# A change to a kernel

A Trainium2 kernel in raw Bass. Each change is traced through the code before it is run; then its result is given, and at the end why.

## The inputs

From the reference program:

~~~python
kernel_name = 'mk_seq_preln_d2_jaxref_r8_dc6c08'
~~~

The reference program's inputs, by name, type and shape:

~~~text
L0_attn_x: float32 [4, 1024, 128]
L0_attn_Wq: float32 [1024, 128]
L0_attn_Wk: float32 [1024, 128]
L0_attn_Wv: float32 [1024, 128]
L0_attn_Wa: float32 [1024, 128]
L0_attn_ba: float32 [1024]
L0_attn_Wb: float32 [16, 128]
L0_attn_bb: float32 [16]
L0_attn_Wg: float32 [1024, 128]
L0_attn_Wo: float32 [128, 1024]
L0_attn_qcw: float32 [1024, 1, 4]
L0_attn_qcb: float32 [1024]
L0_attn_kcw: float32 [1024, 1, 4]
L0_attn_kcb: float32 [1024]
L0_attn_vcw: float32 [1024, 1, 4]
L0_attn_vcb: float32 [1024]
L0_attn_ln_w: float32 [64]
L0_attn_ln_b: float32 [64]
L0_ffn_gate_w: float32 [8, 128]
L0_ffn_gate_b: float32 [8]
L0_ffn_w1: float32 [8, 128, 512]
L0_ffn_b1: float32 [8, 512]
L0_ffn_w2: float32 [8, 512, 128]
L0_ffn_b2: float32 [8, 128]
L1_attn_w_qkv: float32 [384, 128]
L1_attn_w_out: float32 [128, 128]
L1_attn_b_out: float32 [128]
L1_ffn_wqkv: float32 [2, 128, 1536]
L1_ffn_q_scale: float32 [2, 64]
L1_ffn_k_scale: float32 [2, 64]
L1_ffn_wo: float32 [2, 512, 128]
L1_ffn_ln_g: float32 [2, 128]
L1_ffn_ln_b: float32 [2, 128]
L1_ffn_w1: float32 [2, 128, 682]
L1_ffn_b1: float32 [2, 682]
L1_ffn_w2: float32 [2, 341, 128]
L1_ffn_b2: float32 [2, 128]
~~~

## The kernel

This version passes the check below. Parts that the changes do not touch are left out, as marked.

~~~python
from contextlib import ExitStack
import numpy as np
import concourse.bass as bass
from concourse import mybir
F32 = mybir.dt.float32
ALU = mybir.AluOpType
ACT = mybir.ActivationFunctionType
AX = mybir.AxisListType
P = 128
NB, T, D = 4, 1024, 128
NT = NB * T
TPB = T // P
NTILE = NT // P
BANK = 512
# ... lines 15 to 21 left out
    def at(self, key=0):
        if self.counter.counting:
            assert key not in self.value, key
            self.counter.total += self.step
            self.value[key] = self.counter.total
        return self.sem, self.step
class Waits:
    def __init__(self, engine, counting):
        self.engine, self.counting, self.seen = engine, counting, {}
    def wait_ge(self, signal, key=0):
        if self.counting:
            return
        v = signal.value[key]
        if self.seen.get(signal.sem, 0) < v:
            self.seen[signal.sem] = v
            self.engine.wait_ge(signal.sem, v)
class Counting:
    def then_inc(self, sem, step):
        return self
# ... lines 41 to 45 left out
class Core:
    def __init__(self, nc, ctx):
        self.nc, self.ctx = nc, ctx
        self.banks = ctx.enter_context(nc.psum_tensor("banks", [P, 8 * BANK], F32))
# ... lines 50 to 64 left out
    def bank(self, n, k=1):
        return self.banks[:, n * BANK:(n + k) * BANK]
    def sb(self, ctx, name, shape):
        return ctx.enter_context(self.nc.sbuf_tensor(name, shape, F32))
# ... lines 69 to 75 left out
    e.tensor_scalar(y.bitcast(I32), x.bitcast(I32), 1, None, ALU.arith_shift_right).then_inc(*s.at((key, "half")))
# ... lines 77 to 85 left out
class Norm:
# ... lines 87 to 114 left out
    def act_root(self, e, q, b, eps):
        gs = slice(b * TPB, (b + 1) * TPB)
        q.wait_ge(self.s_mv, gs.stop - 1)
        e.activation(self.var[:, gs], self.mv[:, gs, 1], ACT.Sqrt, bias=eps[:, 0:1]).then_inc(*self.s_deviation.at(b))
# ... lines 119 to 128 left out
class Transposed:
    def __init__(self, c, ctx, name, src, dst, norm, affine=None):
        self.c, self.src, self.dst, self.norm, self.affine = c, src, dst, norm, affine
        self.xn = [c.sb(ctx, f"{name}_xn{i}", [P, 4, D]) for i in range(2)]
        self.s_row, self.s_full, self.s_done = (c.sem(f"s_cols_{n}") for n in ("row", "turned", "done"))
# ... lines 134 to 140 left out
        bank = self.c.bank(n % 2)
# ... lines 142 to 147 left out
    def empty(self, e, q, n):
# ... lines 149 to 152 left out
        else:
            e.activation(out, self.c.bank(n % 2), ACT.Copy).then_inc(*self.s_done.at(n))
# ... lines 155 to 167 left out
SEG, CK = 32, 16
NSEG, NCK = T // SEG, SEG // CK
# ... lines 170 to 177 left out
class DeltaSetup:
# ... lines 179 to 204 left out
    def sync(self, e, q):
# ... lines 206 to 218 left out
        for n in range(NTILE // 4):
            bi, t0 = divmod(n * BANK, T)
            q.wait_ge(self.s_xnT, n)
            e.dma_start(self.xn_dram[0:P - 1, bi, PAD + t0:PAD + t0 + BANK], self.xnT[n % 2][0:P - 1, :]).then_inc(*self.w_xn[n % 2].at(n))
        for bi in range(NB):
# ... lines 224 to 226 left out
        for n, bias, tap in (("q", "qcb", TAPS - 1), ("k", "kcb", TAPS - 1), ("v", "vcb", TAPS - 1), ("a", "ba", 0)):
            q.wait_ge(self.s_wcopy, (n, 1, tap))
            e.dma_start(a.wT[n][P - 1:P, tap, :], k["L0_attn_" + bias]).then_inc(*self.l_bias.at(n))
# ... lines 230 to 255 left out
        n, half, j = self.scalings[i]
# ... lines 257 to 263 left out
        n, half, j = self.order[o]
# ... lines 265 to 287 left out
        rows = slice(32 * (n // 2), 32 * (n // 2) + 32)
# ... lines 289 to 309 left out
    def act_rows(self, e, q, n):
# ... lines 311 to 314 left out
        e.activation(self.xnT[n % 2][:], self.c.bank(n % 2), ACT.Copy).then_inc(*self.s_xnT.at(n))
    def act_block(self, e, q, o):
        n, half, j = self.order[o]
# ... lines 318 to 324 left out
    def scalar(self, e, q):
        c, a = self.c, self.a
        q.wait_ge(self.s_wb)
        e.activation(a.wbT[:], c.bank(4)[:, 0:32], ACT.Copy).then_inc(*self.s_wb_copy.at())
# ... lines 329 to 331 left out
        for n in range(groups):
# ... lines 333 to 335 left out
            e.activation(a.beta[rows, part], c.bank(2 + n % 2)[rows, :], ACT.Sigmoid,
                         bias=self.bb[rows, 0:1]).then_inc(*self.s_beta.at(n))
# ... lines 338 to 344 left out
        e.activation(a.beta8[:], a.beta[:], ACT.Copy, scale=1 / 8).then_inc(*self.s_beta8.at())
# ... lines 346 to 352 left out
class DeltaRule:
    def __init__(self, c, k, x_in, x1, xn_dram, decays, cst, fill, nseg=NSEG):
        self.fill = fill
        self.c, self.x_in, self.x1, self.xn_dram, self.decays, self.cst, self.nseg = c, x_in, x1, xn_dram, decays, cst, nseg
# ... lines 357 to 389 left out
        self.s_full, self.s_p, self.s_u, self.s_carried = sig("full"), sig("p"), sig("u"), sig("carried")
        self.s_evac, self.s_squared, self.s_root, self.s_state = sig("evac"), sig("squared"), sig("root"), sig("state")
        self.s_gwhole, self.s_half = sig("gwhole"), sig("half")
# ... lines 393 to 395 left out
        self.s_p2, self.s_prep, self.s_step, self.s_wt, self.s_st, self.s_o = (
            sig(n) for n in ("p2", "prep", "step", "wt", "st", "o"))
        self.s_a2, self.s_vt, self.s_g2, self.s_moment, self.s_centred, self.s_recip, self.s_turn, self.s_add = (
            sig(n) for n in ("a2", "vt", "g2", "moment", "centred", "recip", "turn", "add"))
        self.ring, self.slot = [], {}
        self.s_gh = sig("gh")
        self.s_gx, self.s_wm, self.s_x, self.s_xt, self.s_mid, self.s_cross = (sig(n) for n in ("gx", "wm", "x", "xt", "mid", "cross"))
        self.gbank = c.bank(2).rearrange("p (t z j) -> p t z j", z=2, j=CK)
# ... lines 404 to 413 left out
    def ubank(self, n):
        return self.c.bank((6, 7, 2, 3)[n])
    def take(self, q, key):
        n = self.slot.setdefault(key, len(self.slot))
# ... lines 418 to 424 stand in the diff
    def pe_project(self, e, q, n, s, half):
        b = self.take(q, (n, s, half))
        xs = self.xseg[s % 4]
        q.wait_ge(self.l_seg[s % 4], s)
        taps = TAPS if n in CONV else 1
        for m in range(4):
            ct = 4 * half + m
            for j in range(taps):
                off = j if taps > 1 else PAD
                t = e.matmul(b[:, m * SW:(m + 1) * SW].rearrange("p (b t) -> p b t", b=NB), self.wT[n][:, j, ct * P:(ct + 1) * P],
                             xs[:, :, off:off + SEG], start=(j == 0), stop=(j == taps - 1))
        t.then_inc(*self.s_full.at((n, s, half)))
    def pe_project_rows(self, e, q, n, s, half):
        b = self.take(q, (n, s, half))
        xs, part = self.xseg[s % 4], slice(half * BANK, half * BANK + BANK)
        taps = TAPS if n in CONV else 1
        q.wait_ge(self.l_seg[s % 4], s)
        for j in range(taps):
            off = j if taps > 1 else PAD
            for bi in range(NB):
                t = e.matmul(b[bi * SEG:(bi + 1) * SEG, :], xs[:, bi, off:off + SEG], self.wT[n][:, j, part], start=(j == 0),
                             stop=(j == taps - 1))
        t.then_inc(*self.s_full.at((n, s, half)))
    def pe_gram(self, e, q, s, par):
        b = self.take(q, ("gram", s, par))
        kq, ps = self.kq[s % 2], slice(par * DK, (par + 1) * DK)
        q.wait_ge(self.s_evac, ("k", s, 1))
        q.wait_ge(self.s_evac, ("q", s, 1))
# ... lines 453 to 457 left out
        t.then_inc(*self.s_full.at(("gram", s, par)))
    def pe_time_rows(self, e, q, s, half):
        b = self.take(q, ("rows", s, half))
        kq = self.kq[s % 2]
        q.wait_ge(self.s_evac, ("k", s, 1))
# ... lines 463 to 466 left out
        t.then_inc(*self.s_full.at(("rows", s, half)))
    def pe_turn(self, e, q, s, half):
# ... lines 469 to 473 left out
        t.then_inc(*self.s_full.at(("turn", s, half)))
    def pe_moment(self, e, q, s, which):
        b = self.c.bank(4)
        if s + 1 < self.nseg:
            q.wait_ge(self.s_p2, (s + 1, 1))
# ... lines 479 to 484 left out
        for m in range(8):
            t = e.matmul(b[:, 0:P], self.cst["row_mean"][:], of[:, 4 * m:4 * m + 4, :].rearrange("p i t -> p (i t)"),
                         start=(m == 0), stop=(m == 7))
        t.then_inc(*self.s_full.at((which, s)))
    def pe_gate(self, e, q, s, half):
# ... lines 490 to 497 stand in the diff
        for ct in range(NCT):
            t = e.matmul(b[:, 0:D], self.y[:, ct, :], self.woT[:, ct, :],
                         start=(ct == 0), stop=(ct == NCT - 1))
        t.then_inc(*self.s_full.at(("out", s)))
    def pe_P(self, e, q, s, ch):
        kq, pb = self.kq[s % 2], self.c.bank(4, 2)
        js = slice(ch * CK, (ch + 1) * CK)
        if ch:
            q.wait_ge(self.s_p2, (s, 0))
        elif s == 0:
            q.wait_ge(self.s_zeroed, 1)
        else:
# ... lines 510 to 517 stand in the diff
            for ct in range(NCT):
                for bi in (pair, pair + 1):
                    for par in range(2):
                        ps, at = slice(par * DK, (par + 1) * DK), par * BANK + ct * DK
                        t = e.matmul(pb[bi * SEG:(bi + 1) * SEG, at:at + DK], kq[ps, ct * NB + bi, js].rearrange("p t z -> p (t z)"),
                                     self.ST[ps, bi * NCT + ct, :], start=True, stop=True)
# ... lines 524 to 530 stand in the diff
        for ct in range(NCT):
            for par in range(2):
                x, at = 16 * par + 2 * ct, par * BANK + ct * DK
                for bi in range(NB):
                    rows = slice(bi * SEG, (bi + 1) * SEG)
                    t = e.matmul(xb[rows, at:at + DK], G[rows, :, :, 8 * par + ct].rearrange("p z t -> p (z t)"),
                                 self.Wt[rows, x:x + 2, :].rearrange("p h i -> p (h i)"), start=True, stop=True)
        t.then_inc(*self.s_x.at((s, n)))
# ... lines 539 to 548 left out
    def pe_U(self, e, q, s):
        q.wait_ge(self.s_evac, ("rows", s, 1))
        q.wait_ge(self.s_wt, s)
        for pair in range(0, NB, 2):
# ... lines 553 to 556 left out
            for ct in range(NCT):
                for bi in (pair, pair + 1):
                    rows = slice(bi * SEG, (bi + 1) * SEG)
                    for par in range(2):
                        k0, x = ct * P + par * DK, 16 * par + 2 * ct
                        t = e.matmul(self.ubank(bi)[par * DK:(par + 1) * DK, ct * DK:(ct + 1) * DK], self.Kt[rows, k0:k0 + DK],
# ... lines 563 to 565 left out
    def tensor(self, e, q):
        for n in "kq":
            for half in range(2):
                self.pe_project(e, q, n, 0, half)
        for half in range(2):
# ... lines 571 to 615 stand in the diff
                self.pe_moment(e, q, s, "dev")
            if s >= 0:
                for n in range(2):
                    self.pe_turn(e, q, s, n)
                self.pe_gate(e, q, s, 0)
                self.pe_gate(e, q, s, 1)
                self.pe_out(e, q, s)
    def act_project(self, e, q, n, s, half):
        b = self.held((n, s, half))
        q.wait_ge(self.s_full, (n, s, half))
        if s >= 2:
            q.wait_ge(self.s_p, (s - 2, 1))
        e.activation(self.kq[s % 2][:, half * R // 2:(half + 1) * R // 2, :, "kq".index(n)], b.rearrange("p (r t) -> p r t", t=SEG),
                     ACT.Silu).then_inc(*self.s_evac.at((n, s, half)))
    def act_project_rows(self, e, q, n, s, half):
        q.wait_ge(self.s_full, (n, s, half))
        if n == "v":
            q.wait_ge(self.s_a2, s)
        elif s:
            q.wait_ge(self.s_vt, s - 1)
# ... lines 636 to 659 stand in the diff
        if n:
            q.wait_ge(self.s_x, (s, 0))
        elif s:
            q.wait_ge(self.s_x, (s - 1, 2))
        e.activation(self.Gx[:], self.G1[:], ACT.Identity, scale=rows_of[:, n // 2:n // 2 + 1],
                     bias=rows_of[:, 3:4]).then_inc(*self.s_gx.at((s, n)))
    def act_time_rows(self, e, q, s, half):
        key = ("rows", s, half)
        q.wait_ge(self.s_full, key)
        if s:
            q.wait_ge(self.s_u, (s - 1, 3))
        e.activation(self.Kt[:, half * BANK:(half + 1) * BANK], self.held(key), ACT.Copy, scale=1 / 8).then_inc(*self.s_evac.at(key))
# ... lines 672 to 682 left out
    def act_gram_bank(self, e, q, g):
# ... lines 684 to 691 left out
        e.activation(self.gbank[:, :, 1, :], self.g2[:, 1, :, js], ACT.Copy).then_inc(*self.s_gbank.at(g))
    def act_out(self, e, q, s):
        key = ("out", s)
        q.wait_ge(self.s_full, key)
        if s:
            q.wait_ge(self.s_add, s - 1)
        e.activation(self.orow[:], self.c.bank(5)[:, 0:D], ACT.Copy).then_inc(*self.s_evac.at(key))
    def act_root(self, e, q, s):
        q.wait_ge(self.s_moment, ("dev", s))
        q.wait_ge(self.s_centred, s)
        e.activation(self.mom[:], self.var[:], ACT.Sqrt, bias=self.c.eps[:, 0:1]).then_inc(*self.s_root.at(s))
    def act_state(self, e, q, s):
        for n in range(2):
            q.wait_ge(self.s_u, (s, 1))
            e.activation(self.ST[:, 8 * n:8 * n + 8, :].rearrange("p r v -> p (r v)"), self.ubank(n),
                         ACT.Copy).then_inc(*self.s_state.at((s, n)))
    def act_square(self, e, q, s):
        q.wait_ge(self.s_centred, s)
        if s:
            q.wait_ge(self.s_full, ("turn", s - 1, 1))
        e.activation(self.o1[:], self.o2[s % 2][:], ACT.Square).then_inc(*self.s_squared.at(s))
    def act_affine(self, e, q, s, half):
        key = ("turn", s, half)
        q.wait_ge(self.s_full, key)
        if s:
            q.wait_ge(self.s_y, (s - 1, half))
        for m in range(4):
            ct = 4 * half + m
            t = e.activation(self.oT[:, ct, :], self.held(key)[:, m * P:(m + 1) * P], ACT.Identity, scale=self.lnw[:, ct:ct + 1],
                             bias=self.lnb[:, ct:ct + 1])
        t.then_inc(*self.s_evac.at(key))
    def act_gate(self, e, q, s, half):
        cc = slice(4 * half, 4 * half + 4)
        q.wait_ge(self.s_full, ("g", s, half))
        if s:
            q.wait_ge(self.s_y, (s - 1, half))
        e.activation(self.og[:, cc, :].rearrange("p c t -> p (c t)"), self.held(("g", s, half)),
                     ACT.Sigmoid).then_inc(*self.s_evac.at(("g", s, half)))
    def scalar(self, e, q):
        for n in "kq":
            for half in range(2):
# ... lines 733 to 783 stand in the diff
            if s == self.nseg - 1:
                self.act_square(e, q, s)
                self.act_root(e, q, s)
            if s >= 0:
# ... lines 788 to 791 left out
                self.act_out(e, q, s)
# ... lines 793 to 797 left out
    def pool_add(self, e, q, s):
        q.wait_ge(self.s_evac, ("out", s))
        q.wait_ge(self.l_row, (s, NB - 1))
        e.tensor_tensor(self.xrow[:], self.xrow[:], self.orow[:], ALU.add).then_inc(*self.s_add.at(s))
    def pool_history(self, e, q, s, t):
        lo = t // QK * QK
        at = self.a2[s % 2][:, :, t:t + 1].broadcast_to([P, 32, t - lo])
# ... lines 805 to 817 left out
    def pool_prepare(self, e, q, s, ch):
        t0 = s * SEG + ch * CK
        quarters = lambda x: x.rearrange("p i (h t) -> p i h t", h=2)
        bc = self.beta8[:, t0:t0 + CK].rearrange("p (o h t) -> p o h t", o=1, h=2).broadcast_to([P, 32, 2, QK])
        dk = quarters(self.dk[:, :, ch * CK:(ch + 1) * CK])
        q.wait_ge(self.s_cum, (s, QK - 1))
        if s:
            q.wait_ge(self.s_rest, (s - 1, "late", 2 * ch + 1))
            q.wait_ge(self.s_mid, (s - 1, 2 * ch, "mul"))
        e.tensor_tensor(dk[:, :, :, 1:], quarters(self.dc[s % 2][:, :, ch * CK:(ch + 1) * CK])[:, :, :, 0:QK - 1],
                        bc[:, :, :, 1:], ALU.mult).then_inc(*self.s_dk.at((s, ch, 0)))
        e.tensor_copy(dk[:, :, :, 0], bc[:, :, :, 0]).then_inc(*self.s_dk.at((s, ch, 1)))
# ... lines 830 to 848 left out
    def pool_next(self, e, q, s, ch):
        both = self.P2[ch][:, :, QK:, :].rearrange("p i t z -> p i (t z)")
        end = ch * CK + QK - 1
        q.wait_ge(self.s_cum, (s, QK - 1))
        q.wait_ge(self.s_rest, (s, "half", "later")) if ch else q.wait_ge(self.s_p2, (s, 0))
# ... lines 854 to 857 left out
    def pool_half(self, e, q, s):
        both = self.P2[1][:].rearrange("p i t z -> p i (t z)")
        q.wait_ge(self.s_p2, (s, 1))
        q.wait_ge(self.s_cum, (s, "last"))
        over = self.last[s % 2][:, 0, :].rearrange("p (i o) -> p i o", o=1).broadcast_to([P, 32, SEG])
        e.tensor_tensor(both, both, over, ALU.mult).then_inc(*self.s_rest.at((s, "half")))
        q.wait_ge(self.s_rest, (s, "half"))
        self.pool_less(e, q, s, 2)
    def pool_from_half(self, e, q, s):
        P2, X = self.P2[1], self.X
        q.wait_ge(self.s_xt, (s, 1))
        e.tensor_tensor(P2[:, :, 0:QK, 1], P2[:, :, 0:QK, 1], X[:, :, CK:CK + QK], ALU.subtract).then_inc(*self.s_rest.at((s, "half", "q")))
        later = P2[:, :, QK:, :]
        e.tensor_tensor(later, later, X[:].rearrange("p i (z t) -> p i t z", z=2)[:, :, QK:, :],
                        ALU.subtract).then_inc(*self.s_rest.at((s, "half", "later")))
    def pool_cross(self, e, q, s, n):
        at = n * QK + HAND
# ... lines 875 to 885 left out
    def pool_query(self, e, q, s, ch):
        of_q, last, n = self.P2[ch][:, :, :, 1], QK - 1, 2 * ch
        q.wait_ge(self.s_xt, (s, n))
        q.wait_ge(self.s_rest, (s, "next", ch))
        e.tensor_tensor(of_q[:, :, QK:], of_q[:, :, QK:], self.X[:, :, CK + QK:], ALU.subtract).then_inc(*self.s_cross.at((s, n, "q")))
        q.wait_ge(self.s_cross, (s, n, "q"))
        e.tensor_tensor(of_q, of_q, self.dc[s % 2][:, :, ch * CK:(ch + 1) * CK], ALU.mult).then_inc(*self.s_cross.at((s, n, "decayed")))
        q.wait_ge(self.s_cross, (s, n, "decayed"))
        e.tensor_tensor(of_q[:, :, last], of_q[:, :, last], self.X[:, :, CK + last], ALU.subtract).then_inc(*self.s_pq.at((s, ch)))
    def pool_gate(self, e, q, s, half):
        cc = slice(4 * half, 4 * half + 4)
        if s:
            q.wait_ge(self.s_full, ("out", s - 1))
        q.wait_ge(self.s_evac, ("g", s, half))
        q.wait_ge(self.s_evac, ("turn", s, half))
        e.tensor_tensor(self.y[:, cc, :], self.oT[:, cc, :], self.og[:, cc, :], ALU.mult).then_inc(*self.s_y.at((s, half)))
    def over_i(self):
        return self.mom[:].rearrange("p (o t) -> p o t", o=1).broadcast_to([P, 32, SEG])
    def pool_centre(self, e, q, s, half):
        part = self.o2[s % 2][:, 16 * half:16 * half + 16, :]
        q.wait_ge(self.s_moment, ("mean", s))
        q.wait_ge(self.s_full, ("mean", s))
        e.tensor_tensor(part, part, self.over_i()[:, 0:16], ALU.subtract).then_inc(*(self.s_centred.at(s) if half else self.s_half.at(s)))
# ... lines 909 to 913 left out
    def pool_cumulate(self, e, q, s, j0, j1):
        of_step = lambda x, j: x[:].rearrange("p i (h t) -> p h i t", t=QK)[:, :, :, j]
        A, dc, last = self.a2[s % 2], self.dc[s % 2], self.last[s % 2]
# ... lines 917 to 926 left out
        if j1 == QK:
# ... lines 928 to 932 left out
            e.tensor_tensor(last[:, 0:NCK, :], of_quarter[:, :, 0], of_quarter[:, :, 1], ALU.mult).then_inc(*self.s_cum.at((s, "last")))
            q.wait_ge(self.s_cum, (s, "last"))
            e.tensor_tensor(last[:, NCK, :], last[:, 0, :], last[:, 1, :], ALU.mult).then_inc(*self.s_cum.at((s, "chunk")))
# ... lines 936 to 940 left out
    def pool_gram_rows(self, e, q, s):
        q.wait_ge(self.s_g2, s)
        for ch in range(NCK):
            v = self.g2[:, 0, :, ch * CK:(ch + 1) * CK]
            bc = self.beta8[:, s * SEG + ch * CK:s * SEG + (ch + 1) * CK].rearrange("p (t o) -> p t o", o=1).broadcast_to([P, CK, CK])
            e.tensor_tensor(v, v, bc, ALU.mult).then_inc(*self.s_bg.at((s, ch, "beta")))
            flat = self.g2[:].rearrange("p z t j -> p z (t j)")
            own = ch * CK + SEG + 1
            q.wait_ge(self.s_bg, (s, ch, "beta"))
            e.memset(flat[:, 0, own:own + (CK - 2) * (SEG + 1) + 1:SEG + 1], 1.0).then_inc(*self.s_bg.at((s, ch, "one")))
            e.memset(flat[:, 1, own - SEG:own - SEG + (CK - 2) * (SEG + 1) + 1:SEG + 1], 0.0).then_inc(*self.s_bg.at((s, ch)))
    def gpsimd(self, e, q):
        self.pool_cumulate(e, q, 0, 0, QK)
        self.pool_prepare(e, q, 0, 0)
# ... lines 955 to 963 stand in the diff
            for n in range(2):
                self.pool_decay(e, q, s, n)
            self.pool_cross(e, q, s, 1)
            self.pool_older(e, q, s, 0)
            self.pool_query(e, q, s, 0)
            self.pool_prepare(e, q, s, 1)
            self.pool_half(e, q, s)
            if older >= 0:
                self.pool_scale(e, q, older)
            for n in range(2, 4):
                self.pool_decay(e, q, s, n)
# ... lines 975 to 1003 stand in the diff
            if s == self.nseg - 1:
                self.pool_centre(e, q, s, 0)
                self.pool_centre(e, q, s, 1)
                self.pool_scale(e, q, s)
            if s >= 0:
                self.pool_gate(e, q, s, 0)
                self.pool_gate(e, q, s, 1)
                self.pool_add(e, q, s)
    def dve_gates(self, e, q, s):
        q.wait_ge(self.s_evac, ("a", s, 1))
# ... lines 1014 to 1019 left out
    def dve_values(self, e, q, s):
        q.wait_ge(self.s_evac, ("v", s, 1))
        if s:
            q.wait_ge(self.s_prep, (s - 1, "sub"))
            q.wait_ge(self.s_rest, (s - 1, "less", 3))
        e.transpose(self.bv[:].rearrange("p i t -> p (i t)"),
                    self.va[:].rearrange("p i x -> p (i x)")).then_inc(*self.s_vt.at(s))
    def dve_gram_rows(self, e, q, s):
        q.wait_ge(self.s_evac, ("gram", s, 1))
        if s:
            q.wait_ge(self.s_gbank, 2 * s - 1)
        rows = self.G1[:].rearrange("p z t (h o) -> p (z t) h o", o=1).broadcast_to([P, 2 * CK, H0, 2])
        e.transpose(self.g2[:].rearrange("p z t j -> p (z t) j"), rows).then_inc(*self.s_g2.at(s))
    def dve_moment(self, e, q, s, which):
        q.wait_ge(self.s_full, (which, s))
        if which == "mean" and s:
            q.wait_ge(self.s_scaled, s - 1)
        if which == "dev" and s:
            q.wait_ge(self.s_root, s - 1)
        e.tensor_reduce((self.mom if which == "mean" else self.var)[:], self.c.bank(4)[:, 0:P].rearrange("p (i t) -> p t i", t=SEG),
                        AX.X, ALU.add).then_inc(*self.s_moment.at((which, s)))
# ... lines 1041 to 1043 left out
    def dve_turn(self, e, q, s):
        q.wait_ge(self.s_scaled, s)
        q.wait_ge(self.s_full, ("dev", s))
# ... lines 1047 to 1053 left out
    def dve_first(self, e, q, s):
        self.dve_P(e, q, s, 0)
        q.wait_ge(self.s_p2, (s, 0))
# ... lines 1057 to 1065 left out
    def dve_quarter(self, e, q, s, n):
# ... lines 1067 to 1069 left out
        for t in range(lo + 1, lo + QK):
# ... lines 1071 to 1073 left out
            gram = self.gbank[:, tc - 1, :, lo % CK:tc + 1].rearrange("p z (o j) -> p z o j", o=1).broadcast_to([P, 2, 32, width])
# ... lines 1075 to 1082 left out
            e.tensor_tensor(prod, both, gram, ALU.mult).then_inc(*step.at((s, t, "product")))
# ... lines 1084 to 1091 left out
    def dve_cross(self, e, q, s, n):
        t1, ch = (n + 1) * QK, (n + 1) // 2
        x = self.X[:, :, t1 % CK:t1 % CK + HAND]
        more = s + 1 < self.nseg
# ... lines 1096 to 1133 left out
        e.tensor_tensor(self.W[:, :, t1:t1 + HAND], self.P2[ch][:, :, t1 % CK:t1 % CK + HAND, 0], x, ALU.add).then_inc(
            *self.s_mid.at((s, n, "add")))
    def dve_last(self, e, q, s, ch):
        t1, step = (ch + 1) * CK, self.s_step
        gq = self.gbank[:, CK - 1, 1, QK:].rearrange("p (o j) -> p o j", o=1).broadcast_to([P, 32, QK])
        q.wait_ge(step, (s, t1 - 1, "w"))
        e.tensor_tensor(self.tmp[:, 1], self.W[:, :, t1 - QK:t1], gq, ALU.mult).then_inc(*step.at((s, "last", ch, "q")))
        q.wait_ge(step, (s, "last", ch, "q"))
        e.tensor_reduce(self.O[:, :, t1 - 1], self.tmp[:, 1], AX.X, ALU.add).then_inc(*step.at((s, "last", ch, "o")))
    def dve_out(self, e, q, s, ch):
        js = slice(ch * CK, (ch + 1) * CK)
        q.wait_ge(self.s_step, (s, "last", ch, "o"))
        q.wait_ge(self.s_pq, (s, ch))
        if s >= 2:
            q.wait_ge(self.s_turn, s - 2)
        e.tensor_tensor(self.o2[s % 2][:, :, js], self.P2[ch][:, :, :, 1], self.O[:, :, js], ALU.subtract).then_inc(*self.s_o.at((s, ch)))
    def dve_state(self, e, q, s):
        q.wait_ge(self.s_step, (s, SEG - 1, "w"))
        q.wait_ge(self.s_hist, (s, "half"))
# ... lines 1153 to 1168 stand in the diff
        for i, w in enumerate((self.H, self.ST)):
            e.memset(w[:], 0.0).then_inc(*self.s_zeroed.at(i))
        self.dve_gates(e, q, 0)
        self.dve_gram_rows(e, q, 0)
        self.dve_values(e, q, 0)
        q.wait_ge(self.s_zeroed, 1)
        for s in range(self.nseg):
# ... lines 1176 to 1181 left out
        if self.nseg >= 2:
# ... lines 1183 to 1191 left out
    def put_decays(self, e, q, s):
        q.wait_ge(self.s_cum, (s, "chunk"))
        if s >= 2:
            for bi in range(NB):
                q.wait_ge(self.l_ab[bi], (s - 2, 1))
        e.dma_start(self.decays[s % 2], self.last[s % 2][:, NCK, :]).then_inc(*self.w_decays.at(s))
    def spread_decays(self, e, q, s):
        q.wait_ge(self.w_decays, s)
        for bi in range(NB):
            if s:
                q.wait_ge(self.s_decay, (s - 1, bi))
            for par in range(2):
                at = bi * 32 + par * 16
                src = self.decays[s % 2, at:at + 16, :].rearrange("(o x) i -> o (x i)", o=1).broadcast_to([DK, 8 * DK])
                e.dma_start(self.ab[par * DK:(par + 1) * DK, 8 * bi:8 * bi + 8, :].rearrange("p r v -> p (r v)"),
                            src).then_inc(*self.l_ab[bi].at((s, par)))
    def put_rows(self, e, q, o):
        q.wait_ge(self.s_add, o)
        for b in range(NB):
            e.dma_start(self.x1[b, o * SEG:(o + 1) * SEG, :], self.xrow[b * SEG:(b + 1) * SEG, :]).then_inc(*self.w_row.at((o, b)))
    def get_rows(self, e, q, o):
        if o:
            q.wait_ge(self.w_row, (o - 1, NB - 1))
        for b in range(NB):
            e.dma_start(self.xrow[b * SEG:(b + 1) * SEG, :], self.x_in[b, o * SEG:(o + 1) * SEG, :]).then_inc(*self.l_row.at((o, b)))
    def sync(self, e, q):
        self.fill.begin(q)
# ... lines 1219 to 1237 stand in the diff
CAPACITY = -(-5 * NT // (4 * NE))
CT = CAPACITY // P
SLOTS = NE * CAPACITY
FAR = 2 * SLOTS
NOBODY = float(2 * NT)
assert CAPACITY % P == 0
class ExpertFFN:
    def __init__(self, c, k, X, cst, sent, back, x_loaded, home, late, pieces):
        self.c, self.k, self.X, self.cst, self.sent, self.back = c, k, X, cst, sent, back
# ... lines 1247 to 1260 left out
            self.to = sb("to", [P, NTILE], mybir.dt.uint32)
# ... lines 1262 to 1275 left out
    def sync(self, e, q):
# ... lines 1277 to 1281 left out
        for dst, n in ((self.first, "slot_first"), (self.limit, "slot_limit"), (self.rank, "rank"), (self.token, "token")):
            e.dma_start(dst[:], self.cst[n]).then_inc(*self.l_gate.at(n))
# ... lines 1284 to 1287 left out
        for signal, key, dst, src in self.late:
            e.dma_start(dst, src).then_inc(*signal.at(key))
        q.wait_ge(self.w_sent, NTILE - 1)
        rows = lambda a, x: a[x * CAPACITY:(x + 1) * CAPACITY, :].rearrange("(n p) d -> p n d", p=P)
# ... lines 1292 to 1369 left out
    def pe_counts(self, e, q, b):
# ... lines 1371 to 1377 left out
        e.matmul(c.bank(5)[:, cols], self.cst["ones"][:], flat, start=True, stop=True).then_inc(*self.s_counts.at(b))
# ... lines 1379 to 1422 left out
    def dve_slots(self, e, q, b):
# ... lines 1424 to 1428 left out
        ex, eq, oh, pre, slot = self.ex, self.eq, self.oh, self.pre, self.slot
# ... lines 1430 to 1446 left out
        e.tensor_reduce(slot[:, gs], pre[:, gs], AX.X, ALU.add).then_inc(*r.at(("slot", b)))
        q.wait_ge(r, ("slot", b))
        e.tensor_copy(self.to[:, gs], slot[:, gs]).then_inc(*self.s_index.at(b))
# ... lines 1450 to 1477 left out
    def act_rows(self, e, q, n):
# ... lines 1479 to 1481 left out
        for g in range(4 * n, 4 * n + 4):
            e.activation(self.xn[:, g, 0:D], self.X[:, g, :], ACT.Identity, scale=self.norm.rstd[:, g:g + 1],
                         bias=self.minus[:, g:g + 1]).then_inc(*self.s_xn.at(g))
    def act_turned(self, e, q, n):
# ... lines 1486 to 1488 left out
        e.activation(self.xnT[n % 2][:], self.c.bank(n % 2), ACT.Copy).then_inc(*self.s_columns.at(n))
    def scalar(self, e, q):
# ... lines 1491 to 1513 left out
        for x in range(NE):
            if x >= 2:
                q.wait_ge(self.s_down, x - 2)
            for f in range(NF):
                u = x * NF + f
                q.wait_ge(self.s_up, u)
                e.activation(self.hid[x % 2][:, f, :], c.bank(2 + 2 * (u % 2), 2)[:, 0:CAPACITY], ACT.Relu,
                             bias=self.b1[:, x, f:f + 1]).then_inc(*self.s_relu.at(u))
# ... lines 1522 to 1530 left out
        self.c, self.X, self.back, self.fill = c, X, back, fill
        self.rows, self.gate = c.sb(ctx, "b_rows", [P, NTILE, D]), c.sb(ctx, "b_gate", [P, NTILE])
# ... lines 1533 to 1546 left out
class Fill:
# ... lines 1548 to 1550 left out
        self.nothing, tiles = nothing, lambda a: a.rearrange("(n p) d -> n p d", p=P)
# ... lines 1552 to 1554 left out
    def job(self, e, i):
        signal, dst = self.jobs[i]
        e.dma_start(dst, self.nothing[:, 0:dst.shape[1]]).then_inc(*signal.at(i))
    def piece(self, e, s):
        for i in range(3 * s, min(3 * s + 3, len(self.jobs))):
            self.job(e, i)
# ... lines 1561 to 1576 left out
        self.cos, self.sin, self.heads, self.band = sb("cos", [P, T]), sb("sin", [P, T]), sb("heads", [P, HG]), sb("band", [P, KEYS])
# ... lines 1578 to 1584 left out
class BandedProjections:
# ... lines 1586 to 1624 left out
        last = NTILE // 4 - 1
# ... lines 1626 to 1639 left out
    def dve_rotate(self, e, q, i):
        n, z = divmod(i, 2)
        cols, pos = slice(n * BANK, (n + 1) * BANK), slice(n * BANK % T, n * BANK % T + BANK)
        b, dst = self.c.bank(2 + 2 * z, 2), (self.qT, self.kT)[z]
# ... lines 1644 to 1657 left out
    def act_rows(self, e, q, n):
# ... lines 1659 to 1661 left out
        for j in range(4):
            g = 4 * n + j
            e.activation(self.xn[n % 2][:, j, :], self.X[:, g, :], ACT.Identity, scale=self.norm.rstd[:, g:g + 1],
                         bias=self.minus[:, g:g + 1]).then_inc(*self.s_xn.at(g))
    def scalar(self, e, q):
        last = NTILE // 4 - 1
# ... lines 1668 to 1685 left out
    def gpsimd(self, e, q):
        for i in range(2 * NT // BANK):
            n, z = divmod(i, 2)
            cols, dst = slice(n * BANK, (n + 1) * BANK), (self.qT, self.kT)[z]
# ... lines 1690 to 1694 left out
class BandedAttention:
# ... lines 1696 to 1715 left out
    def keys(self, g):
        bi, tt = divmod(g, TPB)
# ... lines 1718 to 1789 left out
    def dve_mask(self, e, q, u):
# ... lines 1791 to 1795 left out
        e.tensor_tensor_reduce(out=self.S[u % self.NS][:, 0:w], in0=self.c.bank(r)[:, 0:w], in1=self.W.band[:, m0:m0 + w],
                               scale=-HD ** -0.5, scalar=3e38, op0=ALU.add, op1=ALU.min,
# ... lines 1798 to 1805 left out
        rows = self.misc.rearrange("p (m r d) -> p m r d", m=HG, r=HG)
# ... lines 1807 to 1904 left out
        for half, dst in enumerate((self.b1a, self.b1g)):
# ... lines 1906 to 1920 left out
        half, Y, Hs = D // 2, self.Y, self.ap
# ... lines 1922 to 1945 left out
class LocalAttention:
    def __init__(self, c, ctx, k, Y, Hs, W, l, cst_dram, hT, ffn, entrance=None, early=True):
        self.c, self.k, self.Y, self.Hs, self.W, self.l, self.cst_dram, self.hT = c, k, Y, Hs, W, l, cst_dram, hT
        self.entrance, self.ffn, self.early = entrance, ffn, early
        with ExitStack() as actx:
            sb = lambda name, shape: c.sb(actx, f"d{l}_" + name, shape)
            ring = lambda n, name, shape: [sb(f"{name}{i}", shape) for i in range(n)]
# ... lines 1953 to 1970 left out
        self.ring, self.slot = [], {}
    def heads(self, a):
# ... lines 1973 to 2012 left out
    def held(self, what, g):
        return self.c.bank(5 + self.slot[what, g] % 3)
# ... lines 2015 to 2021 left out
    def pe_project(self, e, q, g, which):
        q.wait_ge(self.s_edge)
        for what in which:
            z = "qkv".index(what)
            b = self.take(q, (what, g))
            q.wait_ge(self.s_cols, (g // 4, 1))
            e.matmul(b, self.hT[:, g * P:(g + 1) * P], self.W.wqkv[:, z * INNER:(z + 1) * INNER], start=True,
                     stop=True).then_inc(*self.s_proj.at((g, what)))
# ... lines 2030 to 2039 left out
        for par in range(2):
# ... lines 2041 to 2051 left out
        for par in range(2):
# ... lines 2053 to 2064 left out
        for par in range(2):
# ... lines 2066 to 2117 left out
    def act_cols(self, e, q, n):
        half, c0 = D // 2, n * BANK
        more = BANK - n % 2
# ... lines 2121 to 2123 left out
    def act_project(self, e, q, g):
        raw, sw = self.raw[g % 2], self.sw[g % 2]
        if g >= 2:
            q.wait_ge(self.s_rot, (g - 2, "sum"))
        for z, what in enumerate("qk"):
            q.wait_ge(self.s_proj, (g, what))
            e.activation(raw[:, z, :], self.held(what, g), ACT.Copy).then_inc(*self.s_raw.at((g, what)))
        q.wait_ge(self.s_raw, (g, "k"))
        e.activation(sw[:], raw[:], ACT.Square).then_inc(*self.s_sq.at(g))
        q.wait_ge(self.s_proj, (g, "v"))
        if g >= 5:
            q.wait_ge(self.s_out, g - 5)
            q.wait_ge(self.l_vs[(g - 5) % 3], (g - 5, 1))
            q.wait_ge(self.l_vs[(g - 4) % 3], (g - 4, 1))
        e.activation(self.V[g % 5][:], self.held("v", g), ACT.Copy).then_inc(*self.s_v.at(g))
# ... lines 2139 to 2144 left out
    def act_turn_qk(self, e, q, g):
# ... lines 2146 to 2151 left out
        nxt = g + 1
# ... lines 2153 to 2211 left out
        S, low = self.S[g % 2], self.low[g % 2]
# ... lines 2213 to 2215 left out
        for par in range(2):
# ... lines 2217 to 2223 left out
        for par in range(2):
# ... lines 2225 to 2249 left out
        e.tensor_scalar(sc[:, 0, :], sc[:, 0, :], -QK_SCALE, None, ALU.mult).then_inc(*self.s_tab.at("scale"))
# ... lines 2251 to 2333 left out
        last = NT // BANK - 1
# ... lines 2335 to 2385 left out
        batch, half = (n + 3) // 2, TPB // 2
# ... lines 2387 to 2406 left out
        self.loads, self.wait, self.after = loads, wait, after
# ... lines 2408 to 2414 left out
        for signal, key, dst, src in self.loads:
            e.dma_start(dst, src).then_inc(*signal.at(key))
def constants():
# ... lines 2418 to 2422 left out
    keep["nothing"] = np.tile(np.where(np.arange(D + 1) < D, 0.0, NOBODY), (P, 1))
# ... lines 2424 to 2444 left out
    half = np.arange(0, DH, 2, dtype=f32)
# ... lines 2446 to 2450 left out
    scale = np.concatenate([base[None, :] ** power[:, None]] * 2, 1).astype(f32)
# ... lines 2452 to 2480 left out
    rows = [w[0], w[0][:, ::-1], w[1], w[1][:, ::-1]]
# ... lines 2482 to 2492 left out
def build(nc, shapes, phases="ABCD", nseg=NSEG, x_from="L0_attn_x"):
# ... lines 2494 to 2501 left out
    rows = lambda a: a.rearrange("b (n p) d -> p (b n) d", p=P)
    with ExitStack() as ctx:
        c = Core(nc, ctx)
        cst = {n: c.sb(ctx, "k_" + n, list(a.shape)) for n, a in keep.items()}
# ... lines 2506 to 2508 left out
        fill = Fill(c, sent, back, cst["nothing"], (c.loads_const, list(keep)[-1]))
# ... lines 2510 to 2584 left out
~~~

## The check

Each version is built for the chip and then run in the instruction-level simulator with its race detector on. The run must end, and the outputs must be finite and agree with the reference within bounds. A version can fail by a data race, a semaphore race, a deadlock, NaN or inf, wrong values, a read of memory that it has not written, or a refusal by the build. The simulator fills memory that was never written with NaN and refuses most reads of bytes that still belong to an earlier tile.

## Change 1, to the kernel above

~~~diff
--- before.py
+++ after.py
@@ -418,7 +418,8 @@
         if len(self.ring) == n:
             self.ring.append(key)
         if n >= 2:
-            q.wait_ge(self.s_evac, self.ring[n - 2])
+            last = self.ring[n - 2]
+            q.wait_ge(self.s_evac, ("gram", last[1], 1) if last[0] == "gram" else last)
         return self.c.bank(n % 2)
     def held(self, key):
         return self.c.bank(self.slot[key] % 2)
@@ -490,8 +491,8 @@
         self.pe_project(e, q, "g", s, half)
     def pe_out(self, e, q, s):
         b = self.c.bank(5)
-        if s + 2 < self.nseg:
-            q.wait_ge(self.s_p2, (s + 2, 1))
+        if s + 3 < self.nseg:
+            q.wait_ge(self.s_p2, (s + 3, 1))
         if s:
             q.wait_ge(self.s_evac, ("out", s - 1))
         q.wait_ge(self.s_y, (s, 1))
@@ -510,8 +511,8 @@
             q.wait_ge(self.s_p2, (s - 1, 1))
             if s >= 2:
                 q.wait_ge(self.s_moment, ("dev", s - 2))
-            if s >= 3:
-                q.wait_ge(self.s_evac, ("out", s - 3))
+            if s >= 4:
+                q.wait_ge(self.s_evac, ("out", s - 4))
         for pair in range(0, NB, 2):
             if s and ch == 0:
                 q.wait_ge(self.s_st if pair else self.s_state, (s - 1, pair + 1))
@@ -524,7 +525,7 @@
         t.then_inc(*self.s_p.at((s, ch)))
     def pe_cross(self, e, q, s, n):
         G, xb = self.Gh if n == 1 else self.Gx, self.c.bank(6, 2)
-        q.wait_ge(self.s_gh, (s, 1)) if n == 1 else q.wait_ge(self.s_gx, (s, n))
+        q.wait_ge(self.s_gh, s) if n == 1 else q.wait_ge(self.s_gx, (s, n))
         q.wait_ge(self.s_wm, (s, n))
         if n:
             q.wait_ge(self.s_xt, (s, n - 1))
@@ -571,45 +572,48 @@
             self.pe_project_rows(e, q, "a", 0, half)
         for half in range(2):
             self.pe_gram(e, q, 0, half)
+        for half in range(2):
             self.pe_project_rows(e, q, "v", 0, half)
         for s in range(self.nseg):
-            old, older, nxt = s - 1, s - 2, s + 1
+            old, older, oldest, nxt = s - 1, s - 2, s - 3, s + 1
             more = nxt < self.nseg
             self.pe_P(e, q, s, 0)
             self.pe_P(e, q, s, 1)
             if more:
                 for half in range(2):
                     self.pe_project_rows(e, q, "a", nxt, half)
-                for half in range(2):
-                    self.pe_project(e, q, "k", nxt, half)
-            self.pe_cross(e, q, s, 0)
             for n in range(2):
                 self.pe_time_rows(e, q, s, n)
+            if more:
+                self.pe_project(e, q, "k", nxt, 0)
+            self.pe_cross(e, q, s, 0)
             if old >= 0:
                 self.pe_moment(e, q, old, "mean")
             if more:
+                self.pe_project(e, q, "k", nxt, 1)
                 for half in range(2):
                     self.pe_project(e, q, "q", nxt, half)
             self.pe_cross(e, q, s, 1)
             if more:
                 for n in range(2):
                     self.pe_gram(e, q, nxt, n)
+            if oldest >= 0:
+                self.pe_out(e, q, oldest)
             if older >= 0:
                 for n in range(2):
                     self.pe_turn(e, q, older, n)
                 for n in range(2):
                     self.pe_gate(e, q, older, n)
-            if more:
-                self.pe_project_rows(e, q, "v", nxt, 0)
             self.pe_cross(e, q, s, 2)
             if more:
-                self.pe_project_rows(e, q, "v", nxt, 1)
-            if older >= 0:
-                self.pe_out(e, q, older)
+                for half in range(2):
+                    self.pe_project_rows(e, q, "v", nxt, half)
             if old >= 0:
                 self.pe_moment(e, q, old, "dev")
             self.pe_carry(e, q, s)
             self.pe_U(e, q, s)
+        if self.nseg >= 3:
+            self.pe_out(e, q, self.nseg - 3)
         for s in (self.nseg - 2, self.nseg - 1):
             if s == self.nseg - 1:
                 self.pe_moment(e, q, s, "mean")
@@ -636,24 +640,25 @@
         e.activation(self.va[:, :, 16 * half:16 * half + 16].rearrange("p i x -> p x i"),
                      self.held((n, s, half)).rearrange("p (x i) -> p x i", i=32),
                      ACT.Sigmoid if n == "a" else ACT.Silu).then_inc(*self.s_evac.at((n, s, half)))
-    def act_gram(self, e, q, s, par):
-        heads = slice(8 * par, 8 * par + 8)
-        v = self.held(("gram", s, par)).rearrange("p (r c t z) -> p c r z t", z=2, c=NCK, t=CK)
-        dst = self.G1[:, :, :, heads].rearrange("p z t r -> p r z t")
-        q.wait_ge(self.s_full, ("gram", s, par))
+    def act_gram(self, e, q, s):
+        assert self.slot[("gram", s, 0)] % 2 == 0
+        v = self.c.bank(0, 2).rearrange("p (r c t z) -> p c r z t", z=2, c=NCK, t=CK)
+        to = lambda x: x[:].rearrange("p z t r -> p r z t")
+        rows_of = self.cst["cross_rows"]
+        for par in range(2):
+            q.wait_ge(self.s_full, ("gram", s, par))
         if s:
             q.wait_ge(self.s_g2, s - 1)
             q.wait_ge(self.s_gx, (s - 1, 2))
             q.wait_ge(self.s_x, (s - 1, 1))
-        rows_of = self.cst["cross_rows"]
-        e.activation(self.Gh[:, :, :, heads].rearrange("p z t r -> p r z t"), v[:, 1], ACT.Identity, scale=rows_of[:, 2:3],
-                     bias=rows_of[:, 3:4]).then_inc(*self.s_gh.at((s, par)))
-        e.activation(dst, v[:, 1], ACT.Copy, scale=-1 / 8).then_inc(*self.s_gwhole.at((s, par)))
-        q.wait_ge(self.s_gwhole, (s, par))
+        e.activation(to(self.Gh), v[:, 1], ACT.Identity, scale=rows_of[:, 2:3], bias=rows_of[:, 3:4]).then_inc(*self.s_gh.at(s))
+        e.activation(to(self.G1), v[:, 1], ACT.Copy, scale=-1 / 8).then_inc(*self.s_gwhole.at(s))
+        q.wait_ge(self.s_gwhole, s)
         for bi in range(NB):
             rows = slice(bi * SEG, bi * SEG + CK)
-            t = e.activation(dst[rows], v[rows, 0], ACT.Copy, scale=-1 / 8)
-        t.then_inc(*self.s_evac.at(("gram", s, par)))
+            t = e.activation(to(self.G1)[rows], v[rows, 0], ACT.Copy, scale=-1 / 8)
+            if bi >= 2:
+                t.then_inc(*self.s_evac.at(("gram", s, bi - 2)))
     def act_cross_gram(self, e, q, s, n):
         rows_of = self.cst["cross_rows"]
         q.wait_ge(self.s_evac, ("gram", s, 1))
@@ -733,51 +738,53 @@
                 self.act_project(e, q, n, 0, half)
         for half in range(2):
             self.act_project_rows(e, q, "a", 0, half)
+        self.act_gram(e, q, 0)
         for half in range(2):
-            self.act_gram(e, q, 0, half)
             self.act_project_rows(e, q, "v", 0, half)
         self.act_cross_gram(e, q, 0, 0)
         self.act_gram_bank(e, q, 0)
         self.act_gate_rows(e, q, 0)
         for s in range(self.nseg):
-            old, older, nxt = s - 1, s - 2, s + 1
+            old, older, oldest, nxt = s - 1, s - 2, s - 3, s + 1
             more = nxt < self.nseg
-            if old >= 1:
-                self.act_root(e, q, old - 1)
+            if older >= 0:
+                self.act_root(e, q, older)
             if more:
                 for half in range(2):
                     self.act_project_rows(e, q, "a", nxt, half)
-                for half in range(2):
-                    self.act_project(e, q, "k", nxt, half)
-            self.act_cross_gram(e, q, s, 2)
             for n in range(2):
                 self.act_time_rows(e, q, s, n)
             if more:
+                self.act_project(e, q, "k", nxt, 0)
+            self.act_cross_gram(e, q, s, 2)
+            if more:
+                self.act_project(e, q, "k", nxt, 1)
                 for half in range(2):
                     self.act_project(e, q, "q", nxt, half)
             self.act_gram_bank(e, q, 2 * s + 1)
             self.act_gate_rows(e, q, 2 * s + 1)
             if more:
-                for n in range(2):
-                    self.act_gram(e, q, nxt, n)
+                self.act_gram(e, q, nxt)
+            if oldest >= 0:
+                self.act_out(e, q, oldest)
             if older >= 0:
                 for n in range(2):
                     self.act_affine(e, q, older, n)
                 for n in range(2):
                     self.act_gate(e, q, older, n)
             if more:
-                self.act_project_rows(e, q, "v", nxt, 0)
+                self.act_cross_gram(e, q, nxt, 0)
             if old >= 0:
                 self.act_square(e, q, old)
             if more:
-                self.act_cross_gram(e, q, nxt, 0)
-                self.act_project_rows(e, q, "v", nxt, 1)
-            if older >= 0:
-                self.act_out(e, q, older)
+                for half in range(2):
+                    self.act_project_rows(e, q, "v", nxt, half)
             self.act_state(e, q, s)
             if more:
                 self.act_gram_bank(e, q, 2 * s + 2)
                 self.act_gate_rows(e, q, 2 * s + 2)
+        if self.nseg >= 3:
+            self.act_out(e, q, self.nseg - 3)
         if self.nseg >= 2:
             self.act_root(e, q, self.nseg - 2)
         for s in (self.nseg - 2, self.nseg - 1):
@@ -955,9 +962,13 @@
         self.pool_gram_rows(e, q, 0)
         self.pool_values(e, q, 0)
         for s in range(self.nseg):
-            old, older, nxt = s - 1, s - 2, s + 1
+            old, older, oldest, nxt = s - 1, s - 2, s - 3, s + 1
             more = nxt < self.nseg
+            if oldest >= 0:
+                self.pool_gate(e, q, oldest, 0)
             self.pool_rest(e, q, s)
+            if oldest >= 0:
+                self.pool_gate(e, q, oldest, 1)
             for t in range(HAND, QK):
                 self.pool_history(e, q, s, t)
             self.pool_next(e, q, s, 0)
@@ -975,29 +986,29 @@
             if more:
                 self.pool_cumulate(e, q, nxt, 0, 2)
             self.pool_cross(e, q, s, 2)
+            self.pool_from_half(e, q, s)
             for t in range(2 * QK + HAND, 3 * QK):
                 self.pool_history(e, q, s, t)
-            self.pool_from_half(e, q, s)
             self.pool_next(e, q, s, 1)
-            if old >= 0:
-                self.pool_centre(e, q, old, 0)
+            for half in range(2):
+                if old >= 0:
+                    self.pool_centre(e, q, old, half)
             self.pool_cross(e, q, s, 3)
-            if old >= 0:
-                self.pool_centre(e, q, old, 1)
-            for half in range(2):
-                if older >= 0:
-                    self.pool_gate(e, q, older, half)
             self.pool_older(e, q, s, 1)
             self.pool_older(e, q, s, 2)
             if more:
                 self.pool_cumulate(e, q, nxt, 2, QK)
+                self.pool_gram_rows(e, q, nxt)
+                self.pool_prepare(e, q, nxt, 0)
+            if oldest >= 0:
+                self.pool_add(e, q, oldest)
             self.pool_query(e, q, s, 1)
             if more:
-                self.pool_prepare(e, q, nxt, 0)
-                self.pool_gram_rows(e, q, nxt)
                 self.pool_values(e, q, nxt)
-            if older >= 0:
-                self.pool_add(e, q, older)
+        if self.nseg >= 3:
+            for half in range(2):
+                self.pool_gate(e, q, self.nseg - 3, half)
+            self.pool_add(e, q, self.nseg - 3)
         if self.nseg >= 2:
             self.pool_scale(e, q, self.nseg - 2)
         for s in (self.nseg - 2, self.nseg - 1):
@@ -1153,16 +1164,16 @@
         q.wait_ge(self.s_x, (s, 2))
         e.transpose(self.Wt[:].rearrange("p x i -> p i x"), self.W).then_inc(*self.s_wt.at(s))
         self.dve_last(e, q, s, 1)
-        self.dve_out(e, q, s, 1)
+        if s:
+            self.dve_moment(e, q, s - 1, "dev")
+        if s + 1 < self.nseg:
+            self.dve_values(e, q, s + 1)
         for n in range(2, 4):
             sv = self.ST[:, 8 * n:8 * n + 8, :].rearrange("p r i -> p (r i)")
             q.wait_ge(self.s_u, (s, n // 2 * 2 + 1))
             q.wait_ge(self.s_decay, (s, n))
             e.tensor_tensor(sv, sv, self.ubank(n), ALU.add).then_inc(*self.s_st.at((s, n)))
-        if s + 1 < self.nseg:
-            self.dve_values(e, q, s + 1)
-        if s:
-            self.dve_moment(e, q, s - 1, "dev")
+        self.dve_out(e, q, s, 1)
     def vector(self, e, q):
         for n in (6, 7):
             q.wait_ge(self.setup.w_xn[n % 2], n)
@@ -1219,19 +1230,20 @@
         self.load(e, 0)
         self.put_decays(e, q, 0)
         self.spread_decays(e, q, 0)
-        for s in range(self.nseg + 2):
+        for s in range(self.nseg + 3):
             if s + 1 < self.nseg:
                 if s >= 3:
                     q.wait_ge(self.s_full, ("g", s - 3, 1))
                 self.load(e, s + 1)
-            if s >= 2:
-                self.get_rows(e, q, s - 2)
-            self.fill.piece(e, s)
+            if s >= 3:
+                self.get_rows(e, q, s - 3)
+            if s < self.nseg + 2:
+                self.fill.piece(e, s)
             if s + 1 < self.nseg:
                 self.put_decays(e, q, s + 1)
                 self.spread_decays(e, q, s + 1)
-            if s >= 2:
-                self.put_rows(e, q, s - 2)
+            if s >= 3:
+                self.put_rows(e, q, s - 3)
         q.wait_ge(self.w_row, (self.nseg - 1, NB - 1))
 NE, FF = 8, 512
 NF = FF // P
~~~

### Trace

1. The hunks in order.
- `take`: a slot that follows a gram now waits for `("gram", s, 1)`.
- `pe_out`: its p2 wait moves from s+2 to s+3. `pe_P`: its out wait moves from s-3 to s-4. Bank 5.
- `pe_cross`: the `s_gh` key becomes `s`.
- `tensor`: both grams go before v in the prologue; time rows go before k; k is split around cross 0; `pe_out` is one segment later; both v halves follow cross 2; an out for nseg-3 is added.
- `act_gram`: merged over banks 0 and 1; `G1`, `Gh`, `s_gwhole`, `s_evac`.
- `scalar`: matching reorder.
- `gpsimd`: gates move to the next iteration's start; centres are joined; gram rows, prepare and add go before query.
- `dve_state`: the dev moment and values precede the ST adds, and `dve_out` is last.
- `sync`: output rows are one segment later, with nseg+3 trips.

2. Ring slots. Does a gram pair always start on bank 0, as the assertion needs? Prologue: k 0,1; q 2,3; a 4,5; gram 6,7; v 8,9. Trip s=0: a 10,11; rows 12,13; k 14,15; q 16,17; gram 18,19; v 20,21. Trip s=2 adds two turns and two gates after the gram, an even number. The last trip omits a, k, q, gram and v in pairs. Gram 0 is always even.

3. The merged read. `bank(0, 2)` has 1024 columns = r·c·t·z with c=2, t=16, z=2, so r=16. Bank 1 starts at r=8, which is the old `slice(8 * par, ...)`. `v[:, 1]` is [P,16,2,16], and `to(x)` is p r z t of the same shape. The operand has a partition dim and three free dims, in fp32, read by ScalarE from PSUM. Values and head order match the replaced code.

4. Can PE overwrite bank 0 or 1 during that read? `gram0`'s increment is on bi=2 while bi=3 still reads both banks. The slot after gram (v0 at slot 8, or turn 0) would have waited for `("gram", s, 0)`; `("gram", last[1], 1) if last[0] == "gram"` raises that to the bi=3 increment. The next slot waits for the same key. The loop over `s_full` for both par precedes the reads. bi=0 and 1 carry no increment, as the replaced code's bi=0..2 did not; the Trainium skill's PSUM page states ScalarE's queue is strict FIFO. Both banks are protected.

5. Would waiting for gram1 hang the prologue? Had v0 been issued between grams, it would. The added `for half in range(2):` puts both grams first, and ACT calls `act_gram(e, q, 0)` before v. In the loop PE issues gram 0,1 and only then out, turns and v. ACT's `act_gram(nxt)` waits for `s_g2` s, `s_gx (s, 2)` and `s_x (s, 1)`; cross 1 precedes the grams on PE, and `act_cross_gram(s, 2)` is earlier on ACT. No cycle.

6. PE and ACT pairing. Both queues run a, rows, k0; PE cross 0 then meets `act_cross_gram(s, 2)`, which waits for `s_x (s, 0)`; then k1, q. k1 at slot 15 waits for rows 1, evacuated before that ACT wait. `act_cross_gram(nxt, 0)` waits for `s_x (s, 2)`; PE's cross 2 precedes v and needs nothing from ACT after gate. Then square old waits for `s_centred`; from trip 2 on, the slots of v0 and v1 on PE need only the gates' evacuations. Time rows wait for `s_u (s - 1, 3)`, from the preceding trip. These orders agree.

7. Bank 5. At trip s, `pe_out(s-3)` waits for `s_p2 (s, 1)`, so DVE has finished reading P of s from banks 4 and 5. At trip s+1 `pe_P` waits for `("out", s-3)`, namely (s+1)-4. For s=3: out 0 waits for p2 (3,1), and P of s=4 waits for out 0. The tail's `pe_out(nseg - 3)` has no p2 wait, but nseg=32 gives out 28 in trip 31 after `s_p2 (31, 1)`, earlier on the same queue. That is covered.

8. `y`, `oT`, `og`. In trip s the gate of s-3 needs turn and g of s-3, evacuated in trip s-1, and out s-4, issued in trip s-1. `act_affine(s-2)` waits for `s_y (s - 3, half)`, now at Pool's trip start. `pool_rest(s)` stands between the halves; its body is left out, but it formerly opened the trip ahead of all this. Tail: gate 29, out 29, add 29 come before 30 and 31; every segment occurs once.

9. Rows in DRAM. Sync trip s: get s-3, decays s+1, put s-3. `put_decays` needs `s_cum (s+1, "chunk")`, and Pool cumulates nxt before `pool_add(s-3)`. `l_row` is already issued by then. `get_rows` waits for `w_row (s-4, NB-1)`. Trip 34 handles segment 31; `fill.piece` keeps its 34 calls. xrow is ordered.

10. `dve_state`. The dev moment waits for PE dev of s-1, which comes before PE's carry and U and needs square on ACT, in turn the joined `pool_centre`, now before cross 3. Values wait for v, on ACT before `act_state`. None of these shown lines needs `s_st (s, 2)` or `s_o (s, 1)`. `var` is guarded by `s_root (s - 2)`, from `act_root(older)` at the trip top.

11. Pool before `pool_query(s, 1)`. `dve_out(s, 1)` waits for `s_pq (s, 1)`, which now comes after `pool_gram_rows(nxt)`, waiting for `s_g2` nxt. Is `dve_gram_rows(nxt)` ahead of `dve_state(s)` on DVE? Its call in the loop is left out (1096–1133 or 1176–1181). `dve_cross` computes `more`, and early `pool_cumulate(nxt, 0, 2)` needs gates of nxt inside the trip, so nxt work is done there; the place of gram rows is not printed. Likewise, whether `pe_U`'s left-out lines 553–556 wait for `s_o (s, 1)`, which would now follow an add that needs U, cannot be seen. No printed line closes either cycle.

12. Remaining Pool moves. `pool_from_half` waits for `s_xt (s, 1)` itself, and `pool_next(s, 1)` still follows it. `pool_prepare(nxt, 0)` waits for `s_rest` late 1 and `s_mid (s, 0, "mul")`. `pool_values(nxt)` stays after the query, and `dve_values` does not need the query's successor. Accesses stay ordered by their own waits.

13. Weighing. The riskiest new access is the two-bank read in `act_gram`, closed by the altered `take` wait. What remains is a possible deadlock around `dve_out` being last, resting only on unprinted lines. The printed reorders agree across all queues, so a pass is the forecast.

Verdict before the run: it passes the check (chance of passing: 77 in 100).

### Result

The version passed the check. It also gave the right result on a Trainium2 chip.

## Why change 1 passed

A near version failed with a data race:

~~~text
PsumBankConflict: PSUM bank conflict (core 0): PE WRITE(banks) and the earlier Activation READ(banks) both use PSUM bank 0, partitions 96-127, and nothing orders them: the earlier instruction is Activation instruction #60 and engine PE is only synchronized with Activation instructions through #59.
Prior Instruction I-45131 : ACT Activation out=[dt.float32@a_g1_set+49152:[[512, 16], [1, 16], [16, 32]]] in=[dt.float32@banks_set+393216:[[4096, 16], [64, 16], [1, 2], [2, 16]], 0, -0.125, 0] func=ActivationFunctionType.Copy  update:S[s_a_evac]++1
[cut]
~~~

From that version to this one:

~~~diff
--- before.py
+++ after.py
@@ -419,5 +419,6 @@
             self.ring.append(key)
         if n >= 2:
-            q.wait_ge(self.s_evac, self.ring[n - 2])
+            last = self.ring[n - 2]
+            q.wait_ge(self.s_evac, ("gram", last[1], 1) if last[0] == "gram" else last)
         return self.c.bank(n % 2)
     def held(self, key):
~~~

The place most easily broken is the merged `act_gram`. It reads `self.c.bank(0, 2)`, so each of its activations touches both banks, and the last one (`bi` 3) reads rows 96 to 111 of banks 0 and 1. Its increments are split: `bi` 2 posts `("gram", s, 0)` and `bi` 3 posts `("gram", s, 1)`.

In `take`, the slot two after the first gram reuses bank 0. Waiting for `self.ring[n - 2]` would be met by the `bi` 2 increment, while `bi` 3 still reads bank 0. The changed line `("gram", last[1], 1) if last[0] == "gram" else last` makes that slot wait for the `bi` 3 increment.

The near version lacks only this change to `take`. Its message shows it: a PE write and an Activation read of bank 0, partitions 96-127, with PE synchronized through #59 and the reader being #60, a Copy with scale -0.125 that updates `s_a_evac`. That is the `bi` 3 activation. The PE instruction is not named; likely it belongs to the slot after the gram pair.

The rule comes from the message, and the Trainium skill's PSUM page agrees: two engines on one bank and quadrant at once collide. In the old kernel each `act_gram` read only its own bank and posted after its last read.

The trace in hindsight. Step 4 decided it: it found the `bi` 3 read and the wait that covers it, as the near version's message confirms. Step 9's "Trip 34 handles segment 31" holds: with 32 segments the loop has 35 trips, `s` 0 to 34, and `put_rows(e, q, s - 3)` gives 31 at `s` 34; its 34 `fill.piece` calls also hold. Step 11 rested on left-out lines (the place of `dve_gram_rows(nxt)` and part of `pe_U`), and step 8 on the body of `pool_rest`; the pass settles that no deadlock or race arises there in the simulator, and the chip run gave the right result.

To carry over. When two per-bank PSUM evacuations are merged into instructions that each read both banks, check that every reuse of either bank waits for the increment of the last such read, not for the bank's own earlier key.
